# A change to a kernel

A Trainium2 kernel in Tile for eight cores. Each change is traced through the code before it is run; then its result is given, and at the end why.

## The inputs

From the reference program:

~~~python
kernel_name = 'mk_hybrid_d1_jaxref_r8_4687b9'
~~~

The reference program's inputs, by name, type and shape, before any split over the cores:

~~~text
L0_attn_a_inputs: bfloat16 [2, 1024, 512]
L0_attn_a_conv_w: bfloat16 [3, 512, 384]
L0_attn_a_conv_b: bfloat16 [384]
L0_attn_a_wq: bfloat16 [128, 16, 64]
L0_attn_a_bq: bfloat16 [16, 64]
L0_attn_a_wk: bfloat16 [128, 16, 64]
L0_attn_a_bk: bfloat16 [16, 64]
L0_attn_a_wv: bfloat16 [128, 16, 64]
L0_attn_a_bv: bfloat16 [16, 64]
L0_attn_a_wo: bfloat16 [16, 64, 128]
L0_attn_a_bo: bfloat16 [128]
L0_attn_a_proj_w: bfloat16 [128, 512]
L0_attn_a_proj_b: bfloat16 [512]
L0_attn_b_weight_qkv: bfloat16 [6144, 512]
L0_attn_b_weight_proj: bfloat16 [512, 4096]
L0_ffn_gate_w: bfloat16 [16, 512]
L0_ffn_u: bfloat16 [896, 512]
L0_ffn_g: bfloat16 [896, 512]
L0_ffn_d: bfloat16 [512, 896]
~~~

## The kernel

This version passes the check below.

~~~python
import heapq
import numpy as np
import concourse.bass as bass
import concourse.tile as tile
from concourse import mybir
from concourse.libnrt import PhysicalAddress, get_dma_mask_from_physical, logical_to_physical_core_id
from concourse.masks import make_identity
BF = mybir.dt.bfloat16
H = mybir.dt.float16
F32 = mybir.dt.float32
U32 = mybir.dt.uint32
ALU = mybir.AluOpType
AF = mybir.ActivationFunctionType
AX = mybir.AxisListType
ET = mybir.EngineType
GROUPS = [list(range(8))]
EPS = 1e-5
NEG = -1e9
def input_shard_spec():
    return {}
DVE, ACT, POOL = "DVE", "ACT", "POOL"
class Event:
    def __init__(self):
        self.t = None
class Schedule:
    def __init__(self):
        self.t, self.live, self.seq = 0.0, 0, 0
        self.free = {DVE: 0.0, ACT: 0.0, POOL: 0.0}
        self.todo = {DVE: [], ACT: [], POOL: []}
        self.heap = []
        self.fill = None
    def push(self, at, fn):
        self.seq += 1
        heapq.heappush(self.heap, (at, self.seq, fn))
    def chain(self, delay, ops, ev=None, free=0, gap=190.0, urgent=0):
        ops = list(ops)
        def run(i, at):
            eng, ns, fn = ops[i][:3]
            fn()
            self.free[eng] = at + ns
            self.push(at + ns, lambda: self.dispatch(eng, at + ns))
            done = at + (ops[i][3] if len(ops[i]) > 3 else ns)
            if i + 1 < len(ops):
                self.push(done + 130.0, lambda: ready(i + 1, done + 130.0))
                return
            if ev is not None:
                ev.t = done + 180.0
            if free:
                self.push(done, lambda: self.release(free))
        def ready(i, at):
            eng = ops[i][0]
            self.seq += 1
            heapq.heappush(self.todo[eng], (-urgent, self.seq, lambda t: run(i, t)))
            if self.free[eng] <= at:
                self.dispatch(eng, at)
        at = self.t + delay + gap
        self.push(at, lambda: ready(0, at))
    def dispatch(self, eng, at):
        if self.todo[eng] and self.free[eng] <= at:
            heapq.heappop(self.todo[eng])[2](at)
    def release(self, k):
        self.live -= k
    def advance(self):
        while self.heap and self.heap[0][0] <= self.t:
            heapq.heappop(self.heap)[2]()
    def run(self, streams):
        st = [dict(g=g, ready=self.t, wait=None) for g in streams]
        while st or self.heap:
            self.advance()
            if not st and not self.heap:
                break
            for s in st:
                if s["wait"] is not None and s["wait"].t is not None:
                    s["ready"] = max(s["ready"], s["wait"].t)
                    s["wait"] = None
            live = [s for s in st if s["wait"] is None]
            now = [s for s in live if s["ready"] <= self.t]
            if not now or self.live > 6:
                times = [s["ready"] for s in live if s["ready"] > self.t] + [h[0] for h in self.heap[:1]]
                assert times, f"streams wait for each other: {self.t} {self.live} {[s['g'].__name__ for s in st]}"
                t = max(self.t, min(times))
                if self.fill is not None and st and self.live <= 6 and t - self.t > 250.0:
                    self.fill(min(512, int((t - self.t) * 1.6)))
                self.t = t
                continue
            s = now[0]
            try:
                y = next(s["g"])
            except StopIteration:
                st.remove(s)
                continue
            if isinstance(y, Event):
                s["wait"] = y
            elif isinstance(y, tuple):
                s["ready"] = max(self.t, y[1])
            else:
                self.t += y
                s["ready"] = self.t
def cols(n):
    return n / 1.95
def kernel(tc, ins, outs):
    nc = tc.nc
    x_in = ins["L0_attn_a_inputs"]
    out = outs[0]
    edge = np.ones((8, 4, 1), np.float32)
    edge[0, 0:2] = 0.0
    edge[7, 2:4] = 0.0
    edge_t = nc.inline_tensor(edge, name="edge_mask")
    with (
        tc.sbuf_pool(name="wts", bufs=1) as wp_,
        tc.sbuf_pool(name="act", bufs=1) as ap_,
        tc.sbuf_pool(name="rot", bufs=2) as rp,
        tc.sbuf_pool(name="rot1", bufs=1) as r1,
        tc.psum_pool(name="ps", bufs=8) as pp,
        tc.sbuf_pool(name="sh", bufs=1) as sh,
    ):
        class Region:
            def __init__(self, at=0):
                self.at = at
            def tile(self, shape, dt, name):
                t = sh.tile(shape, dt, name=name, offset=self.at)
                n = int(np.prod(shape[1:])) * mybir.dt.size(dt)
                self.at += (n + 31) // 32 * 32
                return t
        aa, ab = Region(), Region()
        S = Schedule()
        chain = S.chain
        def bank(dt=F32, n=512):
            S.live += 1
            return pp.tile([128, n], dt, name="bank", tag="bank")
        cw = aa.tile([128, 12, 384], BF, name="cw")
        cwv = ins["L0_attn_a_conv_w"][:, :, :].rearrange("k (c p) f -> p (k c) f", p=128)
        def load_cw(eng, k):
            eng.dma_start(out=cw[:, 4 * k : 4 * k + 4, :], in_=cwv[:, 4 * k : 4 * k + 4, :])
        load_cw(nc.scalar, 1)
        pid = nc.sync.partition_id()
        xb = wp_.tile([128, 2, 512], BF, name="xb")
        for n in (1, 0):
            nc.sync.dma_start(out=xb[:, n, :], in_=x_in[n, bass.ds(pid * 128, 128), :])
        xh = wp_.tile([4, 512], BF, name="xh")
        lft = (pid * 128 + 1023) % 1024
        rgt = (pid * 128 + 128) % 1024
        nc.sync.dma_start(out=xh[0:2, :], in_=x_in[:, bass.ds(lft, 1), :].rearrange("n p f -> (n p) f"))
        nc.sync.dma_start(out=xh[2:4, :], in_=x_in[:, bass.ds(rgt, 1), :].rearrange("n p f -> (n p) f"))
        msk = wp_.tile([4, 1], F32, name="msk")
        nc.sync.dma_start(out=msk[:], in_=edge_t[bass.ds(pid, 1), :, :].rearrange("a p f -> (a p) f"))
        load_cw(nc.sync, 0)
        load_cw(nc.sync, 2)
        bst = wp_.tile([20, 128], BF, name="bst")
        nc.scalar.dma_start(out=bst[0:3, :], in_=ins["L0_attn_a_conv_b"][:].rearrange("(c p) -> c p", p=128))
        for i, nm in enumerate(("bq", "bv")):
            nc.scalar.dma_start(
                out=bst[3 + 8 * i : 11 + 8 * i, :],
                in_=ins["L0_attn_a_" + nm][:, :].rearrange("(c a) e -> c (a e)", a=2),
            )
        nc.scalar.dma_start(out=bst[19:20, :], in_=ins["L0_attn_a_bo"][:].unsqueeze(0))
        wqkv_a = []
        for nm in ("wq", "wk", "wv"):
            t = aa.tile([128, 1024], BF, name=nm)
            nc.sync.dma_start(out=t[:], in_=ins["L0_attn_a_" + nm][:, :, :].rearrange("d h e -> d (h e)"))
            wqkv_a.append(t)
        wq, wk, wv = wqkv_a
        wo = aa.tile([128, 8, 128], BF, name="wo")
        nc.sync.dma_start(
            out=wo[:], in_=ins["L0_attn_a_wo"][:, :, :].rearrange("(c a) e d -> (a e) c d", a=2)
        )
        pw = wp_.tile([128, 512], BF, name="pw")
        nc.sync.dma_start(out=pw[:], in_=ins["L0_attn_a_proj_w"][:, :])
        pb = wp_.tile([128, 512], BF, name="pb")
        nc.sync.dma_start(out=pb[:], in_=ins["L0_attn_a_proj_b"][:].unsqueeze(0).to_broadcast([128, 512]))
        gate = wp_.tile([128, 4, 16], BF, name="gate")
        nc.sync.dma_start_transpose(gate[:], ins["L0_ffn_gate_w"][:, :])
        gw = wp_.tile([128, 4, 896], BF, name="gw")
        uw = wp_.tile([128, 4, 896], BF, name="uw")
        dw = wp_.tile([128, 7, 512], BF, name="dw")
        nc.sync.dma_start_transpose(gw[:], ins["L0_ffn_g"][:, :])
        nc.sync.dma_start_transpose(uw[:], ins["L0_ffn_u"][:, :])
        nc.sync.dma_start_transpose(dw[:], ins["L0_ffn_d"][:, :])
        qkvT, wpT = [], []
        for g in range(8):
            t = wp_.tile([128, 4, 768], BF, name=f"qkvT{g}")
            nc.sync.dma_start_transpose(t[:], ins["L0_attn_b_weight_qkv"][g * 768 : (g + 1) * 768, :])
            qkvT.append(t)
        for g in range(8):
            t = wp_.tile([128, 4, 512], BF, name=f"wpT{g}")
            nc.sync.dma_start_transpose(t[:], ins["L0_attn_b_weight_proj"][:, g * 512 : (g + 1) * 512])
            wpT.append(t)
        ones = wp_.tile([128, 512], BF, name="ones")
        nc.vector.memset(ones[:], 1.0)
        mhalf = wp_.tile([128, 4], F32, name="mhalf")
        nc.vector.memset(mhalf[:], -0.5)
        mv0 = wp_.tile([128, 3, 2], F32, name="mv0")
        nc.vector.memset(mv0[:], 1.0)
        ident = wp_.tile([128, 128], BF, name="ident")
        make_identity(nc, ident[:])
        idh = wp_.tile([128, 128], H, name="idh")
        nc.gpsimd.tensor_copy(idh[:], ident[:])
        cm = wp_.tile([128, 128], BF, name="cm")
        nc.gpsimd.memset(cm[:], 0.0)
        nc.gpsimd.affine_select(cm[:], cm[:], pattern=[[-1, 128]], base=0, channel_multiplier=1,
                                compare_op=ALU.is_ge, fill=NEG)
        cmT = wp_.tile([128, 128], BF, name="cmT")
        nc.gpsimd.memset(cmT[:], 0.0)
        nc.gpsimd.affine_select(cmT[:], cmT[:], pattern=[[1, 128]], base=0, channel_multiplier=-1,
                                compare_op=ALU.is_ge, fill=NEG)
        mpad = [aa.tile([128, 128], H, name=f"mpad{i}") for i in range(4)]
        for i in range(4):
            nc.gpsimd.memset(mpad[i][:], 0.0)
        vaug = aa.tile([128, 2, 16, 65], H, name="vaug")
        nc.gpsimd.memset(vaug[:, :, :, 64:65], 1.0)
        warm = wp_.tile([128, 1], F32, name="warm")
        nc.scalar.activation(warm[:], mhalf[:, 0:1], AF.Exp)
        xnT = aa.tile([128, 4, 2, 130], H, name="xnT")
        xhn = aa.tile([4, 512], H, name="xhn")
        kT = [aa.tile([128, 8, 128], H, name=f"kT{n}") for n in range(2)]
        qT = [aa.tile([128, 8, 128], H, name=f"qT{n}") for n in range(2)]
        xc = [aa.tile([128, 3, 128], H, name=f"xc{n}") for n in range(2)]
        xres = [aa.tile([128, 512], F32, name=f"xres{n}") for n in range(2)]
        osb = [aa.tile([128, 1024], H, name=f"osb{n}") for n in range(2)]
        oT = [aa.tile([128, 8, 128], H, name=f"oT{n}") for n in range(2)]
        over = Region()
        pT = [(over if i < 2 else aa).tile([128, 8, 128], H, name=f"pT{i}") for i in range(4)]
        mT = [aa.tile([128, 128], H, name=f"mT{i}") for i in range(4)]
        wpad = [ap_.tile([128, 128], H, name=f"wpad{n}") for n in range(2)]
        exq = wp_.tile([128, 896], BF, name="exq")
        x1 = [ap_.tile([128, 512], F32, name=f"x1_{n}") for n in range(2)]
        x2 = [ap_.tile([128, 512], F32, name=f"x2_{n}") for n in range(2)]
        x3 = [ap_.tile([128, 512], F32, name=f"x3_{n}") for n in range(2)]
        mine = [ap_.tile([128, 512], BF, name=f"mine{n}") for n in range(2)]
        bT = wp_.tile([128, 20], F32, name="bT")
        bTb = wp_.tile([128, 8], H, name="bTb")
        b8 = wp_.tile([128, 11], F32, name="b8")
        bo2 = wp_.tile([128, 1], F32, name="bo2")
        yT = ab.tile([128, 4, 2, 128], H, name="yT")
        xd = ab.tile([128, 4, 128], H, name="xd")
        v0 = ab.tile([128, 8, 128], H, name="v0")
        v1 = ab.tile([128, 8, 128], H, name="v1")
        kd = ab.tile([128, 8, 128], H, name="kd")
        vs = ab.tile([128, 8, 128], H, name="vs")
        vd = ab.tile([128, 8, 128], H, name="vd")
        wps = ab.tile([128, 8, 512], H, name="wps")
        tv = ab.tile([128, 32, 128], H, name="tv")
        every = [ab.tile([128, 8, 512], BF, name=f"every{n}") for n in range(2)]
        qs = [ab.tile([128, 4, 128], H, name=f"qs{i}") for i in range(4)]
        def events(k):
            return [Event() for _ in range(k)]
        def ln_ops(n, xt, xn, mask=None, P=128):
            st = rp.tile([128, 6], F32, name="st")
            mv = rp.tile([128, 2], F32, name="mv")
            ve = rp.tile([128, 1], F32, name="ve")
            rs = rp.tile([128, 1], F32, name="rs")
            def scale():
                if mask is not None:
                    nc.vector.tensor_mul(rs[:P], rs[:P], mask)
                nc.vector.tensor_scalar(xn, xt, mv[:P, 0:1], rs[:P], ALU.subtract, ALU.mult)
            return [
                (DVE, 602, lambda: nc.vector.bn_stats(st[:P], xt)),
                (DVE, 75, lambda: nc.vector.bn_aggr(mv[:P], st[:P])),
                (DVE, 70, lambda: nc.vector.tensor_scalar_add(ve[:P], mv[:P, 1:2], EPS)),
                (POOL, 505, lambda: nc.gpsimd.tensor_tensor(rs[:P], ve[:P], mhalf[:P, 0:1], op=ALU.pow)),
                (DVE, 456, scale),
            ]
        def xn_tile(n):
            return rp.tile([128, 512], H, name=f"xn{n}")
        def s_T(xn, dst, ev_in, ev_out):
            yield ev_in
            pt = bank(H, 1024)
            for h in range(4):
                nc.tensor.transpose(pt[:, h * 128 : (h + 1) * 128], xn[:, h * 128 : (h + 1) * 128], idh[:])
            chain(cols(512), [(ACT, 478, lambda: nc.scalar.copy(dst, pt[:, 0:512].rearrange("p (c t) -> p c t", c=4)))],
                  ev_out, 1)
            yield cols(512)
        order = tc.manual_schedule(engines={ET.PE, ET.DVE, ET.Activation, ET.Pool})
        order.__enter__()
        pwarm = bank()
        for i in range(10):
            nc.tensor.matmul(pwarm[:], ones[:, 0:128], ones[:], start=True, stop=True)
        S.live = 0
        S.t = 3400.0
        def keep_clock(n):
            p = pp.tile([128, 512], F32, name="bank", tag="bank")
            nc.tensor.matmul(p[:, 0:n], ones[:, 0:128], ones[:, 0:n], start=True, stop=True)
        S.fill = keep_clock
        ev_n0, ev_T0, ev_c = events(2), events(2), [events(3) for _ in range(2)]
        ev_nh, ev_h, ev_b = Event(), Event(), Event()
        xn0 = [xn_tile(n) for n in range(2)]
        chain(0.0, ln_ops(1, xb[:, 1, :], xn0[1][:]), ev_n0[1], gap=550.0, urgent=1)
        chain(0.0, ln_ops(0, xb[:, 0, :], xn0[0][:]), ev_n0[0], gap=1600.0)
        chain(0.0, ln_ops(2, xh[:], xhn[:], msk[:], 4), ev_nh, gap=2700.0)
        def gconst():
            for n in range(2):
                nc.gpsimd.memset(wpad[n][:], 0.0)
            nc.gpsimd.memset(exq[:], 1.0)
            nc.gpsimd.affine_select(exq[:], exq[:], pattern=[[1, 896]], base=0, channel_multiplier=-56,
                                    compare_op=ALU.is_ge, fill=0.0)
            nc.gpsimd.affine_select(exq[:], exq[:], pattern=[[-1, 896]], base=55, channel_multiplier=56,
                                    compare_op=ALU.is_ge, fill=0.0)
        ev_x = Event()
        chain(0.0, [(POOL, 2800, gconst)], gap=5000.0)
        chain(0.0, [(POOL, 1105, lambda: nc.gpsimd.tensor_add(xres[1][:], xb[:, 1, :], pb[:])),
                    (POOL, 1105, lambda: nc.gpsimd.tensor_add(xres[0][:], xb[:, 0, :], pb[:]))], gap=10500.0)
        def s_halo():
            yield ev_nh
            pth = bank(H, 1024)
            for h in range(4):
                nc.tensor.transpose(pth[:, h * 4 : h * 4 + 4], xhn[:, h * 128 : (h + 1) * 128], idh[0:4, 0:4])
            pthv = pth[:, 0:16].rearrange("p (c s n) -> p c s n", c=4, s=2)
            def put():
                nc.vector.tensor_copy(xnT[:, :, :, 0], pthv[:, :, 0, :])
                nc.vector.tensor_copy(xnT[:, :, :, 129], pthv[:, :, 1, :])
            chain(200.0, [(DVE, 150, put)], ev_h, 1)
            yield 200.0
        def s_bias():
            yield "at", 6800.0
            pbt = bank(BF, 1024)
            nc.tensor.transpose(pbt[:, 0:20], bst[:, :], ident[0:20, 0:20])
            def put():
                nc.vector.tensor_copy(bT[:], pbt[:, 0:20])
                nc.vector.tensor_copy(bTb[:], pbt[:, 11:19])
                nc.vector.tensor_scalar_mul(b8[:, 0:1], bT[:, 0:1], 0.125)
                nc.vector.tensor_scalar_mul(b8[:, 3:11], bT[:, 3:11], 0.125)
            chain(100.0, [(DVE, 300, put)], ev_b, 1)
            yield 100.0
        def s_bo():
            yield "at", 13500.0
            pbo = bank()
            for c in range(8):
                nc.tensor.matmul(pbo[:, 0:1], wo[:, c, :], bTb[:, c : c + 1], start=(c == 0), stop=(c == 7))
            chain(250.0, [(DVE, 70, lambda: nc.vector.tensor_add(bo2[:], pbo[:, 0:1], bT[:, 19:20]))], None, 1)
            yield 250.0
        def s_conv(n):
            yield ev_T0[n]
            if n == 0:
                yield ev_h
                yield ev_b
            pcs = [bank() for _ in range(3)]
            for k in (1, 0, 2):
                if k == 0:
                    yield ev_h
                    yield ev_b
                if k == 2:
                    yield "at", 8700.0
                for c in range(3):
                    for h in range(4):
                        nc.tensor.matmul(pcs[c][:, 0:128], cw[:, 4 * k + h, c * 128 : (c + 1) * 128],
                                         xnT[:, h, n, k : k + 128], start=(k == 1 and h == 0), stop=(k == 2 and h == 3))
                    if k == 2:
                        sc_, bias = (0.125, b8[:, 0:1]) if c == 0 else (1.0, bT[:, c : c + 1])
                        chain(cols(512), [(ACT, 250, lambda c=c, sc_=sc_, bias=bias: nc.scalar.activation(
                            xc[n][:, c, :], pcs[c][:, 0:128], AF.Identity, bias=bias, scale=sc_))], ev_c[n][c], 1)
                    yield cols(512)
        ev_q, ev_k = [events(2) for _ in range(2)], [events(2) for _ in range(2)]
        ev_v = [events(2) for _ in range(2)]
        def s_qkv(n):
            def v(hh):
                pv = bank()
                nc.tensor.matmul(pv[:], xc[n][:, 2, :], wv[:, hh * 512 : (hh + 1) * 512], start=True, stop=True)
                chain(cols(512), [(ACT, 478, lambda: nc.scalar.copy(
                    vaug[:, n, hh * 8 : hh * 8 + 8, 0:64], pv[:].rearrange("p (h e) -> p h e", e=64)))],
                    ev_v[n][hh], 1)
            for hf in range(2):
                cs = slice(4 * hf, 4 * hf + 4)
                yield ev_c[n][0]
                if n == 1 and hf == 0:
                    yield "at", 9800.0
                pq = bank()
                for j in range(4):
                    c = 4 * hf + j
                    nc.tensor.matmul(pq[:, j * 128 : (j + 1) * 128], wq[:, c * 128 : (c + 1) * 128], xc[n][:, 0, :],
                                     start=True, stop=True)
                chain(cols(512), [(DVE, 600, lambda pq=pq, cs=cs: nc.vector.tensor_tensor(
                    qT[n][:, cs, :], pq[:].rearrange("p (a t) -> p a t", a=4),
                    b8[:, 3 + cs.start : 3 + cs.stop].unsqueeze(2).to_broadcast([128, 4, 128]), op=ALU.add))],
                    ev_q[n][hf], 1)
                yield cols(512)
                yield ev_c[n][1]
                if n == 1 and hf == 0:
                    yield "at", 10600.0
                pk = bank()
                for j in range(4):
                    c = 4 * hf + j
                    nc.tensor.matmul(pk[:, j * 128 : (j + 1) * 128], wk[:, c * 128 : (c + 1) * 128], xc[n][:, 1, :],
                                     start=True, stop=True)
                chain(cols(512), [(ACT, 478, lambda pk=pk, cs=cs: nc.scalar.copy(
                    kT[n][:, cs, :], pk[:].rearrange("p (a t) -> p a t", a=4)))], ev_k[n][hf], 1)
                yield cols(512)
            for hh in range(2):
                yield ev_c[n][2]
                yield "at", 11500.0
                v(hh)
                yield cols(512)
        ev_m, ev_e = [events(2) for _ in range(2)], [events(2) for _ in range(2)]
        ev_p, ev_o = [[events(2) for _ in range(2)] for _ in range(2)], [events(2) for _ in range(2)]
        ev_s = [events(2) for _ in range(2)]
        LO, HI = slice(0, 64), slice(64, 128)
        def s_score(n):
            for hf in range(2):
                i = 2 * n + hf
                yield ev_q[n][hf]
                yield ev_k[n][hf]
                sb = [bank(), bank()]
                for s in sb:
                    nc.tensor.matmul(s[:].rearrange("p (a b) -> p a b", a=4), ident[:],
                                     cm[:].unsqueeze(1).to_broadcast([128, 4, 128]), start=True, stop=False)
                for j in range(4):
                    for s, r in zip(sb, (LO, HI)):
                        nc.tensor.matmul(s[:, j * 128 : (j + 1) * 128], qT[n][r, 4 * hf + j, :],
                                         kT[n][r, 4 * hf + j, :], start=False, stop=(j == 3))
                def mx(z, s=sb, i=i):
                    nc.vector.tensor_reduce(out=mpad[i][:, 64 * z : 64 * z + 4],
                                            in_=s[z][:].rearrange("p (a b) -> p a b", a=4),
                                            axis=AX.X, op=ALU.max, negate=True)
                pe = cols(1536) + 216.0
                chain(pe, [(DVE, 1200, lambda mx=mx: (mx(0), mx(1)))], ev_m[n][hf], 2)
                yield pe
        def s_max(n):
            for hf in range(2):
                i = 2 * n + hf
                yield ev_m[n][hf]
                pm = bank(H, 1024)
                nc.tensor.transpose(pm[:, 0:128], mpad[i][:], idh[:])
                chain(cols(128), [(DVE, 131, lambda i=i, pm=pm: nc.vector.tensor_copy(mT[i][:], pm[:, 0:128]))],
                      ev_e[n][hf], 1)
                yield cols(128)
        def s_exp(n):
            for hf in range(2):
                i = 2 * n + hf
                yield ev_e[n][hf]
                sb = [bank(), bank()]
                for s in sb:
                    nc.tensor.matmul(s[:].rearrange("p (a b) -> p a b", a=4), ident[:],
                                     cmT[:].unsqueeze(1).to_broadcast([128, 4, 128]), start=True, stop=False)
                for j in range(4):
                    for s, r, o in zip(sb, (LO, HI), (0, 64)):
                        nc.tensor.matmul(s[:, j * 128 : (j + 1) * 128],
                                         ident[r, o + j : o + j + 1].to_broadcast([64, 128]), mT[i][r, :],
                                         start=False, stop=False)
                for j in range(4):
                    for s, r in zip(sb, (LO, HI)):
                        nc.tensor.matmul(s[:, j * 128 : (j + 1) * 128], kT[n][r, 4 * hf + j, :],
                                         qT[n][r, 4 * hf + j, :], start=False, stop=(j == 3))
                pe = cols(2048) + 216.0
                for z, s in enumerate(sb):
                    chain(pe, [(ACT, 478, lambda i=i, z=z, s=s: nc.scalar.activation(
                        pT[i][:, 4 * z : 4 * z + 4, :], s[:].rearrange("p (a b) -> p a b", a=4), AF.Exp))],
                        ev_p[n][hf][z], 1)
                yield pe
        def s_pv(n):
            for hf in range(2):
                i = 2 * n + hf
                ob = osb[n][:].rearrange("p (b a z e) -> p b a z e", b=2, a=4, z=2)
                for z in range(2):
                    yield ev_p[n][hf][z]
                    yield ev_v[n][hf]
                    o = bank()
                    for j in range(4):
                        nc.tensor.matmul(o[:, j * 65 : j * 65 + 65], pT[i][:, 4 * z + j, :],
                                         vaug[:, n, 8 * hf + 2 * j + z, :], start=True, stop=True)
                    ov = o[:, 0:260].rearrange("p (a e) -> p a e", e=65)
                    rc = rp.tile([128, 4, 1], F32, name="rc")
                    chain(cols(260), [
                        (DVE, 90, lambda rc=rc, ov=ov: nc.vector.reciprocal(rc[:], ov[:, :, 64:65])),
                        (DVE, 335, lambda rc=rc, ov=ov, d=ob[:, hf, :, z, :]: nc.vector.tensor_tensor(
                            d, ov[:, :, 0:64], rc[:].to_broadcast([128, 4, 64]), op=ALU.mult)),
                    ], ev_o[n][hf] if z else None, 1)
                    yield cols(260)
        ev_x1 = events(2)
        xn1 = [xn_tile(n) for n in range(2)]
        def s_out(n):
            ev_oT, ev_o2 = events(2), Event()
            for hf in range(2):
                yield ev_o[n][hf]
                pt = bank(H, 1024)
                for c in range(4):
                    cc = 4 * hf + c
                    nc.tensor.transpose(pt[:, c * 128 : (c + 1) * 128], osb[n][:, cc * 128 : (cc + 1) * 128], idh[:])
                chain(cols(512), [(ACT, 478, lambda hf=hf, pt=pt: nc.scalar.copy(
                    oT[n][:, 4 * hf : 4 * hf + 4, :], pt[:, 0:512].rearrange("p (c t) -> p c t", c=4)))],
                    ev_oT[hf], 1)
                yield cols(512)
            po = None
            for hf in range(2):
                yield ev_oT[hf]
                po = po or bank()
                for c in range(4 * hf, 4 * hf + 4):
                    nc.tensor.matmul(po[:, 0:128], wo[:, c, :], oT[n][:, c, :], start=(c == 0), stop=(c == 7))
                if hf:
                    oT2 = rp.tile([128, 128], H, name="oT2")
                    chain(cols(512), [(DVE, 200, lambda: nc.vector.tensor_scalar_add(oT2[:], po[:, 0:128], bo2[:]))],
                          ev_o2, 1)
                yield cols(512)
            yield ev_o2
            py = bank()
            nc.tensor.matmul(py[:], oT2[:], pw[:], start=True, stop=True)
            chain(cols(512), [(DVE, 602, lambda: (nc.vector.tensor_add(x1[n][:], py[:], xres[n][:]), S.release(1)))]
                  + ln_ops(n, x1[n][:], xn1[n][:]), ev_x1[n], urgent=1)
            yield cols(512)
        CH = ((0, 4), (4, 7))
        class Ffn:
            def __init__(self, n, xn, ev_x):
                self.n, self.xn, self.ev_x = n, xn, ev_x
                self.ev_T, self.ev_h = Event(), events(2)
                self.ev_g, self.ev_g0 = Event(), Event()
            def head(self):
                n = self.n
                xT = self.xT = r1.tile([128, 4, 128], H, name="xT" + str(n))
                yield from s_T(self.xn, xT[:], self.ev_x, self.ev_T)
                yield self.ev_T
                pl = bank()
                for h in range(4):
                    nc.tensor.matmul(pl[:, 0:16], xT[:, h, :], gate[:, h, :], start=(h == 0), stop=(h == 3))
                m8 = rp.tile([128, 8], F32, name="m8")
                nb = rp.tile([128, 1], F32, name="nb")
                th = rp.tile([128, 16], F32, name="th")
                mk = rp.tile([128, 16], F32, name="mk")
                def bias():
                    nc.vector.tensor_scalar(nb[:], m8[:, 0:1], m8[:, 1:2], -0.5, ALU.add, ALU.mult)
                    nc.vector.tensor_scalar(mk[:], pl[:, 0:16], m8[:, 1:2], 0.5, ALU.is_ge, ALU.mult)
                chain(50.0, [
                    (DVE, 81, lambda: nc.vector.max(m8[:], pl[:, 0:16])),
                    (DVE, 270, bias, 130),
                    (ACT, 158, lambda: nc.scalar.activation(th[:], pl[:, 0:16], AF.Tanh, bias=nb[:])),
                    (DVE, 85, lambda: nc.vector.scalar_tensor_tensor(
                        out=wpad[n][:, 0:16], in0=th[:], scalar=1.0, in1=mk[:], op0=ALU.add, op1=ALU.mult)),
                ], self.ev_g, 1, urgent=1)
                self.ev_g0.t = S.t + 50.0
                yield 50.0
            def up(self):
                n = self.n
                yield self.ev_g0
                xT = self.xT
                hh = self.hh = r1.tile([128, 7, 128], H, name="hh" + str(n))
                ev_w = Event()
                def proj(p, wt, i):
                    lo, hi = CH[i]
                    for c in range(lo, hi):
                        o = slice((c - lo) * 128, (c - lo + 1) * 128)
                        for h in range(4):
                            nc.tensor.matmul(p[:, o], wt[:, h, c * 128 : (c + 1) * 128], xT[:, h, :],
                                             start=(h == 0), stop=(h == 3))
                W = [(hi - lo) * 128 for lo, hi in CH]
                sgs = []
                for i in range(2):
                    pg = bank()
                    proj(pg, gw, i)
                    sg = rp.tile([128, 512], H, name=f"sg{n}")
                    sgs.append(sg)
                    chain(cols(4 * W[i]), [(ACT, 110 + 0.72 * W[i], lambda i=i, pg=pg: nc.scalar.activation(
                        sgs[i][:, 0 : W[i]], pg[:, 0 : W[i]], AF.Silu))], None, 1)
                    yield cols(4 * W[i])
                hu = rp.tile([128, 512], H, name=f"sw{n}")
                sw = rp.tile([128, 512], H, name=f"sw{n}")
                wT = rp.tile([128, 128], H, name=f"wT{n}")
                yield self.ev_g
                pwT = bank(H, 1024)
                nc.tensor.transpose(pwT[:, 0:128], wpad[n][:], idh[:])
                chain(cols(128), [(ACT, 158, lambda: nc.scalar.copy(wT[:], pwT[:, 0:128]))], ev_w, 1, urgent=1)
                yield cols(128)
                pu0 = bank()
                proj(pu0, uw, 0)
                chain(cols(2048), [(DVE, 600, lambda: nc.vector.tensor_mul(hu[:], sgs[0][:], pu0[:]))], None, 1)
                yield cols(2048)
                yield ev_w
                def expand(i):
                    lo, hi = CH[i]
                    p = bank()
                    for c in range(lo, hi):
                        o = slice((c - lo) * 128, (c - lo + 1) * 128)
                        nc.tensor.matmul(p[:, o], exq[:, c * 128 : (c + 1) * 128], wT[:], start=True, stop=True)
                    return p
                def hid(i):
                    lo, hi = CH[i]
                    return hh[:, lo:hi, :].rearrange("p c t -> p (c t)")
                pe0 = expand(0)
                chain(cols(512), [(DVE, 600, lambda: nc.vector.tensor_mul(hid(0), hu[:], pe0[:]))], self.ev_h[0], 1)
                yield cols(512)
                pe1 = expand(1)
                chain(cols(384), [(DVE, 470, lambda: nc.vector.tensor_mul(sw[:, 0:384], sgs[1][:, 0:384],
                                                                         pe1[:, 0:384]))], None, 1)
                yield cols(384)
                pu1 = bank()
                proj(pu1, uw, 1)
                chain(cols(1536), [(DVE, 470, lambda: nc.vector.tensor_mul(hid(1), sw[:, 0:384], pu1[:, 0:384]))],
                      self.ev_h[1], 1)
                yield cols(1536)
            def down(self, xt, dst, parts=1, tail=(), ev=None):
                w = 512 // parts
                sl = [slice(f0, f0 + w) for f0 in range(0, 512, w)]
                pys = []
                for fs in sl:
                    yield self.ev_h[0]
                    py = bank()
                    pys.append(py)
                    for c in range(4):
                        nc.tensor.matmul(py[:, fs], self.hh[:, c, :], dw[:, c, fs], start=(c == 0), stop=False)
                    yield cols(4 * w)
                for fs, py in zip(sl, pys):
                    yield self.ev_h[1]
                    for c in range(4, 7):
                        nc.tensor.matmul(py[:, fs], self.hh[:, c, :], dw[:, c, fs], start=False, stop=(c == 6))
                    chain(cols(3 * w), [(DVE, 70 + 1.04 * w, lambda fs=fs, py=py: (
                        nc.vector.tensor_add(dst[:, fs], py[:, fs], xt[:, fs]), S.release(1)))] + list(tail), ev,
                          urgent=1)
                    yield cols(3 * w)
        sc = 0.5 / float(np.sqrt(128.0))
        ev_x2, ev_y, ev_x3 = events(2), events(2), events(2)
        xn2 = [xn_tile(n) for n in range(2)]
        xn3 = [xn_tile(n) for n in range(2)]
        ev_xd, ev_kd, ev_v0, ev_v1, ev_vd = Event(), events(2), events(2), events(2), events(2)
        ev_qs, ev_pr, ev_sc, ev_tv, ev_w = events(8), events(8), events(8), events(8), events(8)
        f1 = [Ffn(n, xn1[n], ev_x1[n]) for n in range(2)]
        f2 = [Ffn(n, xn3[n], ev_x3[n]) for n in range(2)]
        QKV = [25600.0 + 2968.0 * g + 700.0 for g in range(8)]
        WP = [48400.0 + 2072.0 * g + 700.0 for g in range(8)]
        def s_down1(n):
            yield from f1[n].down(x1[n][:], x2[n][:], 1, ln_ops(n, x2[n][:], xn2[n][:]), ev_x2[n])
        def s_y(n):
            yield from s_T(xn2[n], yT[:, :, n, :], ev_x2[n], ev_y[n])
        def proj4(dst, lo, rhs, off, ev):
            yield "at", QKV[lo + 3]
            p = bank()
            for g in range(lo, lo + 4):
                o = slice((g - lo) * 128, (g - lo + 1) * 128)
                for h in range(4):
                    nc.tensor.matmul(p[:, o], qkvT[g][:, h, off : off + 128], rhs(h), start=(h == 0), stop=(h == 3))
            chain(cols(2048), [(ACT, 478, lambda: nc.scalar.copy(dst[:, lo : lo + 4, :],
                                                                 p[:].rearrange("p (g t) -> p g t", g=4)))], ev, 1)
            yield cols(2048)
        def s_kd():
            yield ev_y[1]
            yield ev_y[0]
            chain(0.0, [(DVE, 335, lambda: nc.vector.tensor_sub(xd[:], yT[:, :, 0, :], yT[:, :, 1, :]))], ev_xd,
                  gap=0.0)
            yield ev_xd
            for i in range(2):
                yield from proj4(kd, 4 * i, lambda h: xd[:, h, :], 512, ev_kd[i])
        def s_v(n, dst, ev):
            yield ev_y[n]
            for i in range(2):
                yield from proj4(dst, 4 * i, lambda h: yT[:, h, n, :], 640, ev[i])
        def s_vd():
            for i in range(2):
                yield ev_v0[i]
                yield ev_v1[i]
                gs = slice(4 * i, 4 * i + 4)
                chain(0.0, [
                    (DVE, 335, lambda gs=gs: nc.vector.tensor_sub(vd[:, gs, :], v0[:, gs, :], v1[:, gs, :])),
                ], ev_vd[i], gap=0.0)
                chain(0.0, [
                    (DVE, 335, lambda gs=gs: nc.vector.tensor_add(vs[:, gs, :], v0[:, gs, :], v1[:, gs, :])),
                ], ev_vs[i], gap=700.0)
        ev_vs = events(2)
        def s_q():
            yield ev_y[1]
            for g in range(8):
                yield "at", QKV[g]
                if g >= 4:
                    yield ev_pr[g - 4]
                p = bank()
                for j in range(4):
                    for h in range(4):
                        nc.tensor.matmul(p[:, j * 128 : (j + 1) * 128], qkvT[g][:, h, j * 128 : (j + 1) * 128],
                                         yT[:, h, 1, :], start=(h == 0), stop=(h == 3))
                chain(cols(2048), [(ACT, 478, lambda g=g, p=p: nc.scalar.copy(
                    qs[g % 4][:], p[:].rearrange("p (a t) -> p a t", a=4)))], ev_qs[g], 1)
                yield cols(2048)
        prs = [None] * 8
        def s_prod():
            for g in range(8):
                yield ev_qs[g]
                yield ev_kd[g // 4]
                if g >= 3:
                    yield ev_sc[g - 3]
                prs[g] = rp.tile([128, 4, 128], H, name="prd", bufs=3)
                chain(0.0, [(DVE, 335, lambda g=g: nc.vector.tensor_tensor(
                    prs[g][:], qs[g % 4][:], kd[:, g, :].unsqueeze(1).to_broadcast([128, 4, 128]), op=ALU.mult))],
                    ev_pr[g], gap=0.0)
        def s_scale():
            for g in range(8):
                yield ev_pr[g]
                yield ev_vd[g // 4]
                pd = bank()
                nc.tensor.matmul(pd[:], ones[:, 0:128], prs[g][:].rearrange("p a t -> p (a t)"), start=True, stop=True)
                tt = rp.tile([128, 4, 128], H, name="tt")
                ev_sc[g].t = S.t + cols(512)
                chain(cols(512), [
                    (ACT, 478, lambda tt=tt, pd=pd: (nc.scalar.activation(
                        tt[:], pd[:].rearrange("p (a t) -> p a t", a=4), AF.Tanh, scale=sc), S.release(1))),
                    (DVE, 335, lambda g=g, tt=tt: nc.vector.tensor_tensor(
                        tv[:, 4 * g : 4 * g + 4, :], tt[:], vd[:, g, :].unsqueeze(1).to_broadcast([128, 4, 128]),
                        op=ALU.mult)),
                ], ev_tv[g])
                yield cols(512)
        def s_presum():
            yield ev_y[1]
            hs = [rp.tile([128, 2, 512], H, name="hs") for _ in range(2)]
            for g in range(8):
                yield "at", WP[g] + 800.0
                h = hs[g % 2]
                def add(e, o, a, b):
                    return lambda: e.tensor_add(o, a, b)
                if g % 2 == 0:
                    e = nc.gpsimd
                    ops = [(POOL, 1105, add(e, h[:, j, :], wpT[g][:, 2 * j, :], wpT[g][:, 2 * j + 1, :]))
                           for j in range(2)]
                    ops.append((POOL, 1105, add(e, wps[:, g, :], h[:, 0, :], h[:, 1, :])))
                else:
                    e = nc.vector
                    ops = [(DVE, 602, add(e, h[:], wpT[g][:, 0:2, :], wpT[g][:, 2:4, :])),
                           (DVE, 335, add(e, wps[:, g, :], h[:, 0, :], h[:, 1, :]))]
                if g == 6:
                    ops.append((POOL, 200, lambda: [nc.gpsimd.memset(e[:, 0, 0:1], 0.0) for e in every]))
                chain(0.0, ops, ev_w[g], gap=0.0)
        def s_pa():
            pa = None
            for g in range(8):
                yield ev_v0[g // 4]
                yield ev_w[g]
                pa = pa or bank()
                nc.tensor.matmul(pa[:], v0[:, g, :], wps[:, g, :], start=(g == 0), stop=(g == 7))
                if g == 7:
                    chain(cols(512), [(DVE, 602, lambda: (nc.vector.tensor_add(x3[0][:], pa[:], x2[0][:]),
                                                          S.release(1)))]
                          + ln_ops(0, x3[0][:], xn3[0][:]), ev_x3[0], urgent=1)
                yield cols(512)
        def s_p():
            yield ev_tv[0]
            pb_ = bank()
            for g in range(8):
                yield "at", WP[g]
                yield ev_tv[g]
                for j in range(4):
                    nc.tensor.matmul(pb_[:], tv[:, 4 * g + j, :], wpT[g][:, j, :],
                                     start=(g == 0 and j == 0), stop=False)
                yield cols(2048)
            for g in range(8):
                yield ev_w[g]
                yield ev_vs[g // 4]
                nc.tensor.matmul(pb_[:], vs[:, g, :], wps[:, g, :], start=False, stop=(g == 7))
                if g == 7:
                    chain(cols(512), [(DVE, 602, lambda: (nc.vector.scalar_tensor_tensor(
                        out=x3[1][:], in0=pb_[:], scalar=0.5, in1=x2[1][:], op0=ALU.mult, op1=ALU.add), S.release(1)))]
                        + ln_ops(1, x3[1][:], xn3[1][:]), ev_x3[1], urgent=1)
                yield cols(512)
        def attention(n):
            return [s_out(n), s_pv(n), s_exp(n), s_max(n), s_score(n), s_qkv(n), s_conv(n),
                    s_T(xn0[n], xnT[:, :, n, 1:129], ev_n0[n], ev_T0[n])]
        S.run([s_presum(), s_prod(), s_vd(), s_halo(), s_bias(), s_bo(),
               s_down1(1), s_y(1), f1[1].head(), s_down1(0), s_y(0), f1[0].head(), f2[1].head(), f2[0].down(x3[0][:], mine[0][:]), f2[0].head()]
              + attention(1) + attention(0)
              + [f1[1].up(), f1[0].up(), s_kd(), s_v(0, v0, ev_v0), s_scale(), s_pa(),
                 f2[1].down(x3[1][:], mine[1][:], 2), f2[1].up(), s_p(), s_v(1, v1, ev_v1), s_q(), f2[0].up()])
        order.__exit__(None, None, None)
        pieces = [(0, slice(0, 512)), (1, slice(0, 256)), (1, slice(256, 512))]
        with tc.collective(replica_groups=GROUPS, shared_outs=[e[:] for e in every], sems=len(pieces)) as cc:
            for arm in tc.SwitchCoreId([ET.Pool, ET.SP]):
                rank = arm.logical % 8
                ph = [logical_to_physical_core_id(arm.logical - rank + r, arm.node_id_4 & 1, trn_type="TRN2")
                      for r in range(8)]
                masks = [get_dma_mask_from_physical(p, ph[0]) for p in ph]
                root = PhysicalAddress.from_phys(ph[0], node_id=arm.node_id_4)
                for i, (n, fs) in enumerate(pieces):
                    cc.remote_dma(every[n][:, rank, fs], mine[n][:, fs], remote_sem=cc.sems[i], pid=root.pnc,
                                  routing_id=root.rid, dma_engine_mask=masks[rank])
                if rank == 0:
                    for i, (n, fs) in enumerate(pieces):
                        cc.wait_inc(cc.sems[i], sum(bin(m).count("1") for m in masks), acquire=[every[n][:, :, fs]])
                    for n, fs in pieces:
                        nc.sync.dma_start(out=out[n, :, fs].rearrange("(r p) f -> p r f", p=128),
                                          in_=every[n][:, :, fs])
~~~

## The check

Each version is built for the chip and then run in the instruction-level simulator with its race detector on. The run must end, and the outputs must be finite and agree with the reference within bounds. A version can fail by a data race, a semaphore race, a deadlock, NaN or inf, wrong values, a read of memory that it has not written, or a refusal by the build. The simulator fills memory that was never written with NaN and refuses most reads of bytes that still belong to an earlier tile. Tile gives a tile its slot at its first write; tiles of one tag take their slots in the order in which the code first writes them, while other ready work may be reordered; a deadlock over slots is found when the kernel is built.

## Change 1, to the kernel above

~~~diff
--- before.py
+++ after.py
@@ -37,9 +37,12 @@
         def run(i, at):
             eng, ns, fn = ops[i][:3]
             fn()
-            self.free[eng] = at + ns
-            self.push(at + ns, lambda: self.dispatch(eng, at + ns))
             done = at + (ops[i][3] if len(ops[i]) > 3 else ns)
+            end = at + ns
+            if urgent and i + 1 < len(ops) and ops[i + 1][0] == eng:
+                end = max(end, done + 130.0)
+            self.free[eng] = end
+            self.push(end + 0.01, lambda: self.dispatch(eng, end))
             if i + 1 < len(ops):
                 self.push(done + 130.0, lambda: ready(i + 1, done + 130.0))
                 return
@@ -531,36 +534,19 @@
                 xT = self.xT
                 hh = self.hh = r1.tile([128, 7, 128], H, name="hh" + str(n))
                 ev_w = Event()
-                def proj(p, wt, i):
-                    lo, hi = CH[i]
-                    for c in range(lo, hi):
-                        o = slice((c - lo) * 128, (c - lo + 1) * 128)
-                        for h in range(4):
-                            nc.tensor.matmul(p[:, o], wt[:, h, c * 128 : (c + 1) * 128], xT[:, h, :],
-                                             start=(h == 0), stop=(h == 3))
                 W = [(hi - lo) * 128 for lo, hi in CH]
-                sgs = []
-                for i in range(2):
-                    pg = bank()
-                    proj(pg, gw, i)
-                    sg = rp.tile([128, 512], H, name=f"sg{n}")
-                    sgs.append(sg)
-                    chain(cols(4 * W[i]), [(ACT, 110 + 0.72 * W[i], lambda i=i, pg=pg: nc.scalar.activation(
+                sgs = [rp.tile([128, 512], H, name=f"sg{n}") for _ in range(2)]
+                sw = [rp.tile([128, 512], H, name=f"sw{n}") for _ in range(2)]
+                ex1 = r1.tile([128, 384], H, name=f"ex{n}")
+                wT = rp.tile([128, 128], H, name=f"wT{n}")
+                def chunk(p, wt, i, c):
+                    o = slice((c - CH[i][0]) * 128, (c - CH[i][0] + 1) * 128)
+                    for h in range(4):
+                        nc.tensor.matmul(p[:, o], wt[:, h, c * 128 : (c + 1) * 128], xT[:, h, :],
+                                         start=(h == 0), stop=(h == 3))
+                def silu(i, pg):
+                    chain(cols(512), [(ACT, 110 + 0.72 * W[i], lambda: nc.scalar.activation(
                         sgs[i][:, 0 : W[i]], pg[:, 0 : W[i]], AF.Silu))], None, 1)
-                    yield cols(4 * W[i])
-                hu = rp.tile([128, 512], H, name=f"sw{n}")
-                sw = rp.tile([128, 512], H, name=f"sw{n}")
-                wT = rp.tile([128, 128], H, name=f"wT{n}")
-                yield self.ev_g
-                pwT = bank(H, 1024)
-                nc.tensor.transpose(pwT[:, 0:128], wpad[n][:], idh[:])
-                chain(cols(128), [(ACT, 158, lambda: nc.scalar.copy(wT[:], pwT[:, 0:128]))], ev_w, 1, urgent=1)
-                yield cols(128)
-                pu0 = bank()
-                proj(pu0, uw, 0)
-                chain(cols(2048), [(DVE, 600, lambda: nc.vector.tensor_mul(hu[:], sgs[0][:], pu0[:]))], None, 1)
-                yield cols(2048)
-                yield ev_w
                 def expand(i):
                     lo, hi = CH[i]
                     p = bank()
@@ -568,33 +554,64 @@
                         o = slice((c - lo) * 128, (c - lo + 1) * 128)
                         nc.tensor.matmul(p[:, o], exq[:, c * 128 : (c + 1) * 128], wT[:], start=True, stop=True)
                     return p
-                def hid(i):
+                def hid(i, pu):
                     lo, hi = CH[i]
-                    return hh[:, lo:hi, :].rearrange("p c t -> p (c t)")
+                    chain(cols(512), [(DVE, 70 + 1.04 * W[i], lambda: nc.vector.tensor_mul(
+                        hh[:, lo:hi, :].rearrange("p c t -> p (c t)"), sw[i][:, 0 : W[i]], pu[:, 0 : W[i]]))],
+                        self.ev_h[i], 1, urgent=1)
+                pg = bank()
+                for c in range(0, 4):
+                    chunk(pg, gw, 0, c)
+                    if c == 3:
+                        silu(0, pg)
+                    yield cols(512)
+                pg1 = bank()
+                for c in range(4, 7):
+                    if c == 6:
+                        yield self.ev_g
+                        pwT = bank(H, 1024)
+                        nc.tensor.transpose(pwT[:, 0:128], wpad[n][:], idh[:])
+                        chain(cols(128), [(ACT, 158, lambda: nc.scalar.copy(wT[:], pwT[:, 0:128]))], ev_w, 1,
+                              urgent=1)
+                        yield cols(128)
+                    chunk(pg1, gw, 1, c)
+                    if c == 6:
+                        silu(1, pg1)
+                    yield cols(512)
+                pu0 = bank()
+                for c in range(0, 2):
+                    chunk(pu0, uw, 0, c)
+                    yield cols(512)
+                yield ev_w
                 pe0 = expand(0)
-                chain(cols(512), [(DVE, 600, lambda: nc.vector.tensor_mul(hid(0), hu[:], pe0[:]))], self.ev_h[0], 1)
+                chain(cols(512), [(DVE, 600, lambda: nc.vector.tensor_mul(sw[0][:], sgs[0][:], pe0[:]))], None, 1,
+                      urgent=1)
                 yield cols(512)
                 pe1 = expand(1)
-                chain(cols(384), [(DVE, 470, lambda: nc.vector.tensor_mul(sw[:, 0:384], sgs[1][:, 0:384],
-                                                                         pe1[:, 0:384]))], None, 1)
+                chain(cols(384), [(ACT, 371, lambda: nc.scalar.copy(ex1[:], pe1[:, 0:384])),
+                                  (DVE, 250, lambda: nc.vector.tensor_mul(sw[1][:, 0:384], sgs[1][:, 0:384], ex1[:]))],
+                      None, 1)
                 yield cols(384)
+                for c in range(2, 4):
+                    chunk(pu0, uw, 0, c)
+                    if c == 3:
+                        hid(0, pu0)
+                    yield cols(512)
                 pu1 = bank()
-                proj(pu1, uw, 1)
-                chain(cols(1536), [(DVE, 470, lambda: nc.vector.tensor_mul(hid(1), sw[:, 0:384], pu1[:, 0:384]))],
-                      self.ev_h[1], 1)
-                yield cols(1536)
+                for c in range(4, 7):
+                    chunk(pu1, uw, 1, c)
+                    if c == 6:
+                        hid(1, pu1)
+                    yield cols(512)
             def down(self, xt, dst, parts=1, tail=(), ev=None):
                 w = 512 // parts
                 sl = [slice(f0, f0 + w) for f0 in range(0, 512, w)]
-                pys = []
                 for fs in sl:
                     yield self.ev_h[0]
                     py = bank()
-                    pys.append(py)
                     for c in range(4):
                         nc.tensor.matmul(py[:, fs], self.hh[:, c, :], dw[:, c, fs], start=(c == 0), stop=False)
                     yield cols(4 * w)
-                for fs, py in zip(sl, pys):
                     yield self.ev_h[1]
                     for c in range(4, 7):
                         nc.tensor.matmul(py[:, fs], self.hh[:, c, :], dw[:, c, fs], start=False, stop=(c == 6))
@@ -746,7 +763,7 @@
             return [s_out(n), s_pv(n), s_exp(n), s_max(n), s_score(n), s_qkv(n), s_conv(n),
                     s_T(xn0[n], xnT[:, :, n, 1:129], ev_n0[n], ev_T0[n])]
         S.run([s_presum(), s_prod(), s_vd(), s_halo(), s_bias(), s_bo(),
-               s_down1(1), s_y(1), f1[1].head(), s_down1(0), s_y(0), f1[0].head(), f2[1].head(), f2[0].down(x3[0][:], mine[0][:]), f2[0].head()]
+               f1[1].head(), f1[0].head(), s_down1(1), s_y(1), s_down1(0), s_y(0), f2[1].head(), f2[0].down(x3[0][:], mine[0][:]), f2[0].head()]
               + attention(1) + attention(0)
               + [f1[1].up(), f1[0].up(), s_kd(), s_v(0, v0, ev_v0), s_scale(), s_pa(),
                  f2[1].down(x3[1][:], mine[1][:], 2), f2[1].up(), s_p(), s_v(1, v1, ev_v1), s_q(), f2[0].up()])
~~~

### Trace

1. The diff, in order.
 - `run`: `free[eng]` and the re-dispatch time change, with a hold after an urgent op whose successor is on the same engine.
 - `up`: chunked gate and up projections; `sgs`, `sw` and `wT` created at the top; new tile `ex{n}` of 384 fp16 in pool `rot1`; the products are reordered; some chains become urgent.
 - `down`: the two part loops merge into one.
 - `S.run`: the two `f1` heads move ahead of `s_down1` and `s_y`.
 - Touched: PSUM tag `bank`, tags `sg`, `sw`, `wT`, `ex`, and the Python-side emission order. No semaphore is written by hand outside the untouched collective.

2. The hold. `end = max(end, done + 130.0)`, `self.free[eng] = end`, and the successor's `ready(i + 1, done + 130.0)` computes the same sum, so `free[eng] <= at` holds with equality. The re-dispatch event is pushed at `end + 0.01` but calls `dispatch(eng, end)`; if `ready` has already started an op, `free` exceeds `end` and nothing happens. Can an op be stranded? An op queued while the engine is busy is taken by the dispatch belonging to the running op. Each `run` pushes one. No op is lost.

3. Bank count in `up`. `S.live > 6` blocks a step; each step of the new `up` calls `bank()` at most once: `pg`, `pg1`, `pwT` (after `yield self.ev_g`), `pu0`, `pe0` (after `yield ev_w`), `pe1`, `pu1`. So 6 live becomes 7 of 8 slots. Every bank has one chain with `free` 1: `silu` for `pg` and `pg1`, the `wT` copy, the `sw[0]` product, the `ex1` pair, `hid(0)` and `hid(1)`. The pair releases only after its DVE op, later than needed.

4. Can streams block for ever on open banks? Banks held across yields without a pending chain are `pg`/`pg1`/`pu0`/`pu1` (one per `up`, with `pu0` held while `pe0` and `pe1` have chains), one `py` per `down`, `pa` and `pb_`. In the f1 phase that is two ups and up to two `py`; in the f2 phase, the same with `pb_` or `pa` ending before the matching x3. That is below 7, and other live banks have heap events that release them. The `times` assertion has something to take.

5. `down` with `parts=2`. First trip: `fs` 0:256, wait `ev_h[0]`, four matmuls, wait `ev_h[1]`, c=4,5,6, `stop=(c == 6)`, chain. Second trip: a new bank, columns 256:512, both events already set. The lambda binds `fs=fs, py=py`. It releases one bank in the add, once per part. It holds fewer banks than the old form.

6. PSUM flags. In `pg`, chunk c=0 writes columns 0:128 with start at h=0, stop at h=3; c=1 starts again in the same 2 KiB bank. The Trainium skill's PSUM page says `first_mm` clears bits, not data, over the whole bank; each 128-column group is complete by then, so nothing later accumulates there. `pu0` is suspended after c=1 for `pe0` and `pe1`, which sit in other banks, and resumes with a fresh start at c=2. Sums are intact.

7. Values. Old, for i=0: (silu × up) × weight. New: `sw[0]` = `sgs[0]` × `pe0`, then `hid` multiplies by `pu`. The same product, with weights between 0 and 1, so the fp16 intermediate shrinks. Shapes for i=1: `sw[1][:, 0:384]`, `pu[:, 0:384]`, `hh[:, 4:7, :]`, all 384. Each DVE product has at most one PSUM input; `ex1` is copied by ScalarE, which may read PSUM, and `sgs[1]` with `ex1` are both SBUF at partition 0.

8. Space, bytes per partition. `wts` 113,120 (qkvT 49,152; wpT 32,768; gw/uw/dw 21,504; rest 9,696). `act` 14,848. `rot` 23,744. `rot1` before 5,632 (xT 2,048, hh 3,584), plus `ex` 2 × 768 = 1,536, giving 7,168. `sh` is the larger of `aa` 52,832 and `ab` 50,176. Total 211,712 against about 208 KiB, some 212,800. It fits with about 1,100 to spare; builder constants are not printed.

9. Emission order. Events no longer guard `sgs`, `sw` and `ex1`; is each read emitted after its write? `sw[0]` (urgent) reads `sgs[0]` from a non-urgent ACT op. With S the start of the c=3 step, `silu(0)` is ready at S+452; after c=4, c=5, transpose, c=6 and two up chunks, `pe0` starts near S+1640 and its product is ready near S+2092. ACT would need about 1.6 us of backlog. `hid(0)` and `sw[0]` are both urgent on DVE, so lower `seq` wins.

10. The weaker pair: `hid(1)` is urgent, while the DVE write of `sw[1]` is not. With T the start of `pe1`: the copy is ready at T+387, `sw[1]` at T+888, `hid(0)` at T+911, `hid(1)` at T+1697. If DVE is busy at 888, `hid(0)` runs first, to about 1513, and `sw[1]` still goes before 1697. Overtaking needs a further urgent hold: add, bn_stats, bn_aggr and eps total about 1740 ns held. Such a chain would have to start roughly within T−644 to T+888.

11. Where do such chains fall? For f1[0], x2[1]'s chain starts about 2.5 us after f1[1].up ends on PE. `f1[1].up` stands earlier in the list, and with `ev_g` and `ev_w` arriving before they are needed it leaves few gaps, so f1[0]'s `pe1` falls about 2 us after that start, outside the window. For f1[1], x1[0]'s chain would have to trail x1[1]'s by some 7 us; the n=0 attention lag looks smaller, though it is not computed exactly. In f2, both x3 chains precede both ups. `silu(1)` precedes the `ex1` copy on ACT at equal priority, which settles `sgs[1]`.

12. Slots and moved heads. `sg`, `sw` and `wT` have two slots per n; f2's first writes come after f1's reads are emitted. `xT` and `hh` keep their order, and `wpad` is transposed after `ev_g` and before f2's head. Moving heads only alters tie-breaking; `ev_x` still gates them.

13. Weighing. No certain fault appears. The riskiest access is `hid(1)` reading `sw[1]`; if it overtook, a never-written tile would be read. It is held back by the two `c` steps of `pu0` and the three of `pu1` emitted between, an 809 ns margin. The tight space total is the second risk. A pass is forecast.

Verdict before the run: it passes the check (chance of passing: 72 in 100).

### Result

The version read memory that it had not written, or went out of bounds.

~~~text
concourse.bass_interp.WorkerFailure: Worker process crashed during simulation: 1 (exit code 1), 2 (exit code 1), 3 (exit code 1), 4 (exit code 1), 5 (exit code 1), 6 (exit code 1), 7 (exit code 1), 8 (exit code 1)
Worker 1 raised RuntimeError: Attempt to read data for sbuf tensor sw1_817 (id: 155) accessed memory that's uninitialized
(The other workers' errors are in this exception's `raised`, and on stderr.)
~~~

## Trying a fix

Steps 10 and 13 name it: `sw1_817` is an `sw1` tile, and urgent `hid(1)` likely overtakes the non-urgent write of `sw[1]`. Wait for that write before the last `pu1` chunk. Step 9's `sgs[0]` has the same gap. Events fix emission order; equal urgency would expose `sgs[1]`.

~~~diff
--- before.py
+++ after.py
@@ -534,5 +534,5 @@
                 xT = self.xT
                 hh = self.hh = r1.tile([128, 7, 128], H, name="hh" + str(n))
-                ev_w = Event()
+                ev_w, ev_sg, ev_sw = Event(), events(2), Event()
                 W = [(hi - lo) * 128 for lo, hi in CH]
                 sgs = [rp.tile([128, 512], H, name=f"sg{n}") for _ in range(2)]
@@ -547,5 +547,5 @@
                 def silu(i, pg):
                     chain(cols(512), [(ACT, 110 + 0.72 * W[i], lambda: nc.scalar.activation(
-                        sgs[i][:, 0 : W[i]], pg[:, 0 : W[i]], AF.Silu))], None, 1)
+                        sgs[i][:, 0 : W[i]], pg[:, 0 : W[i]], AF.Silu))], ev_sg[i], 1)
                 def expand(i):
                     lo, hi = CH[i]
@@ -584,4 +584,5 @@
                     yield cols(512)
                 yield ev_w
+                yield ev_sg[0]
                 pe0 = expand(0)
                 chain(cols(512), [(DVE, 600, lambda: nc.vector.tensor_mul(sw[0][:], sgs[0][:], pe0[:]))], None, 1,
@@ -591,5 +592,5 @@
                 chain(cols(384), [(ACT, 371, lambda: nc.scalar.copy(ex1[:], pe1[:, 0:384])),
                                   (DVE, 250, lambda: nc.vector.tensor_mul(sw[1][:, 0:384], sgs[1][:, 0:384], ex1[:]))],
-                      None, 1)
+                      ev_sw, 1)
                 yield cols(384)
                 for c in range(2, 4):
@@ -600,4 +601,6 @@
                 pu1 = bank()
                 for c in range(4, 7):
+                    if c == 6:
+                        yield ev_sw
                     chunk(pu1, uw, 1, c)
                     if c == 6:
~~~

An event gets its time only after the chain's last function has been called, so `hid(1)` is queued after the write of `sw[1]` is emitted, and the `sw[0]` product after `silu(0)`. No tile or bank is added. `pu0` or `pu1` may stay open longer, but the awaited chains advance from the heap. The remaining risk is a shifted schedule that uncovers another order resting only on time. Chance of passing: 86 in 100.

The patched version passed the check.

The run confirms that the patch closes the reported read; the patched version was not run on a chip. It cures the fault with events. The wait stands before the last `pu1` chunk, so those four matmuls, which do not read `sw[1]`, can no longer be emitted ahead of its product. `yield ev_sg[0]` guards a read that no run showed failing, and no run tested it alone.

## Why change 1 failed

The deciding rule comes from the code: under `manual_schedule` the emission order is the program order, and Tile cannot order a read after a write emitted later. By the Trainium skill's PSUM page VectorE's queue is strict FIFO, so a chip would multiply whatever bytes stood there. The name `sw1_817` fits both `sw` tiles of an `up` with n=1. The write of `sw[0]` and its reader `hid(0)` are both urgent on DVE and become ready in that order, so the tile read too early is `sw[1]`. In the passing kernel both DVE ops were non-urgent and stayed in ready order.

The trace in hindsight. Step 10 found the right pair, then closed it on nominal times: "the copy is ready at T+387, `sw[1]` at T+888". That assumes the ACT copy starts the moment it is ready and that only urgent holds delay the DVE write. The copy is non-urgent and queues behind every earlier ready ACT op of the other streams. The write also queues behind non-urgent DVE ops of other streams that became ready earlier. Among urgent ops, step 10 counted only the add and layer-norm chain beyond `hid(0)`; the other `up`'s `sw[0]` and `hid` products and the other head's `max` are urgent on DVE too. Which backlog used up the margin is not shown.

Step 11 then dismissed the urgent holds by a lag "not computed exactly", and step 13 treated the spacing of PE steps as a guard.

Step 9's "Events no longer guard" is inexact: the kernel above already passed `None` for the `sgs` and `sw` chains. What the change removed was the equal priority of the `sw` write and its reader on one engine. Step 9 likewise closed `sgs[0]` on an estimated ACT backlog rather than an event. The patched version waits there; whether that read could fail was not run. Step 4's list of banks held without a pending chain leaves out the three `pcs` of `s_conv` and `po` of `s_out`; the run did not fail there. The space total in step 8 recounts correctly.

To carry over. When a change to a priority-driven emission order makes a consumer urgent, or routes its producer through another engine first, check that more than time orders the two: the stream itself emits the producer before it queues the consumer's chain, or an event set by the producer's emission gates the consumer, or the consumer is a later op of the producer's chain, or both stand on one engine with the producer at equal or higher priority and always ready first, or a sequence of these links them. A nominal time margin does not order them.
